# A change to a kernel

A Trainium2 kernel in raw Bass. Each change is traced through the code before it is run; then its result is given, and at the end why.

## The inputs

From the reference program:

~~~python
kernel_name = 'mk_macaron_d1_jaxref_r8_4bf8b1'
~~~

The reference program's inputs, by name, type and shape:

~~~text
L0_attn_x: float32 [4, 512, 256]
L0_attn_Wq: float32 [256, 256]
L0_attn_bq: float32 [256]
L0_attn_Wk: float32 [256, 256]
L0_attn_bk: float32 [256]
L0_attn_Wv: float32 [256, 256]
L0_attn_bv: float32 [256]
L0_attn_Wo: float32 [256, 256]
L0_attn_bo: float32 [256]
L0_ffn_Wg: float32 [8, 256, 256]
L0_ffn_Wu: float32 [8, 256, 256]
L0_ffn_Wd: float32 [8, 256, 256]
L0_ffn_Wr: float32 [256, 8]
L0_ffn_temperature: float32 [1]
~~~

## The kernel

This version passes the check below. Parts that the changes do not touch are left out, as marked.

~~~python
import concourse.bass as bass
from concourse import mybir
from contextlib import ExitStack
F32 = mybir.dt.float32
F32R = mybir.dt.float32r
BF16 = mybir.dt.bfloat16
I32 = mybir.dt.int32
ALU = mybir.AluOpType
ACT = mybir.ActivationFunctionType
AX = mybir.AxisListType
P = 128
BATCH, T, D = 4, 512, 256
E, F = 8, 256
H = 16
HD = D // H
KT = D // P
FT = F // P
NT = BATCH * T // P
QT = T // P
EPS = 1e-5
# ... lines 21 to 24 left out
RSQRT_SEED = float(0x5F3759DF)
CB = E * FT
NBLOCK = 2 * BATCH
NCH = NBLOCK * CB
LAG = 2
NG, NA = 3, 3
NHID, NHT = 3, 2
NWB, NWD, NSTAGE, NST = 2, 2, 3, 3
GH = 4
GR = H // GH
HT = T // 2
HM = P // HD
Q_PARTS = (0, 0, 0, 1, 1, 2)
K_PARTS = (0, 1, 2, 0, 1, 0)
KROWS = len(Q_PARTS) * HD
SROWS = KROWS + 2
LAYOUT = [[(0, 0, 0)], [(1, 0, 0)], [(0, 1, 0), (0, 3, 384)], [(1, 1, 0), (1, 3, 384)],
          [(0, 2, 0), (1, 2, 256)]]
WHERE = {(h, j): (k, c) for k, row in enumerate(LAYOUT) for h, j, c in row}
# ... lines 44 to 52 stand in the diff
    def __init__(self, eng, sem):
        self.eng, self.sem, self.count = eng, sem, 0
    def __call__(self, ins):
        self.count += 1
        ins.then_inc(self.sem, 1)
        self.eng.wait_ge(self.sem, self.count)
M0, PERIOD = 27.1, 4.55
def schedule():
    at = []
    def put(t, *items):
        at.extend((t, it) for it in items)
    for n in range(NCH):
# ... lines 65 to 72 left out
        put(n + 0.85, ("hi", n))
        put(n + 1.35, ("lo", n))
    for q in range(NBLOCK):
# ... lines 76 to 110 stand in the diff
        put(max(2 * m - 1.7, wt_at[m // E] + 0.35), ("wb", m))
        if m >= E:
            put(2 * m + 0.1, ("wdl", m))
# ... lines 114 to 121 stand in the diff
            put(head + 2.3 * f, ("x", b, f))
            for u in range(4):
                put(head + 2.3 * f + 0.5 + 0.4 * u, ("qk", b, f, u))
# ... lines 125 to 149 left out
        for before, it in zip(uses, uses[NA:]):
# ... lines 151 to 156 left out
                break
    return [(x, it) for it, x in t.items()]
# ... lines 159 to 165 stand in the diff
}
def order_of(at, engine):
# ... lines 168 to 175 stand in the diff
            return ctx.enter_context(nc.sbuf_tensor(name, shape, dt))
        def sem(name):
            return ctx.enter_context(nc.semaphore(name))
# ... lines 179 to 181 left out
            return nc.dram_tensor(name, shape, dt, kind="Internal").ap()
        at = schedule()
# ... lines 184 to 189 stand in the diff
                if it[2] in latest:
                    XN_BEFORE[it] = latest[it[2]]
                latest[it[2]] = ("xt" if it[0] == "ln" else "x",) + it[1:]
        x_res = sb("x_res", [P, NT, D])
# ... lines 194 to 196 left out
        wa = sb("wa", [P, 4, KT, 2 * D], F32R)
        wr = sb("wr", [P, KT, 2 * E], F32R)
        temp = sb("temp", [P, 1])
# ... lines 200 to 208 stand in the diff
        stats = sb("stats", [P, NT, 6])
        mv = sb("mv", [P, NT, 2])
# ... lines 211 to 217 stand in the diff
        hid = [sb(f"hid{i}", [P, T]) for i in range(NHID)]
        ht_hi = [sb(f"ht_hi{i}", [P, T], F32R) for i in range(NHT)]
        ht_lo = [sb(f"ht_lo{i}", [P, T], F32R) for i in range(NHT)]
        wb = [sb(f"wb{i}", [P, T]) for i in range(NWB)]
        wt = sb("wt", [QT * E, P])
# ... lines 223 to 225 left out
        zone = sb("zone", [P, QT, E])
        ndist = sb("ndist", [P, QT, E])
        near = sb("near", [P, 2, QT, E])
# ... lines 229 to 235 left out
        k_st = sb("k_st", [P, NST, GH, T], BF16)
# ... lines 237 to 239 left out
        junk = sb("junk", [P, NA, T], BF16)
        mx = [sb(f"mx{i}", [P, GH * QT]) for i in range(2)]
# ... lines 242 to 247 stand in the diff
        x2_lo = sb("x2_lo", [P, KT, T], F32R)
        parts = [sb(f"parts{i}", [P, 3, HT], BF16) for i in range(2)]
        rest = sb("rest", [P, HT])
        def over(name, shape, dt, at):
            return nc.alloc_sbuf_tensor_at(name, shape, dt, offset=at)
        ct_hi = [over(f"ct_hi{i}", [P, KT, HT], F32R, x2_at + 2048 * i) for i in range(2)]
# ... lines 254 to 262 stand in the diff
        wts_dram = dram("wts_rows", (NBLOCK, E, QT, P), F32)
        wd_dram = dram("wd_parts", (E, P, FT * 2 * D), F32)
        qk_dram = dram("qk_parts", (BATCH, 2 * KT, 3, P, T), BF16)
        x_in = [sem(f"x_in{b}") for b in range(BATCH)]
        small_in = sem("small_in")
        stage_in = [sem(f"stage_in{i}") for i in range(NSTAGE)]
        consts = sem("consts")
# ... lines 270 to 273 left out
        a_hi = sem("a_hi")
# ... lines 275 to 281 stand in the diff
        gu_full = sem("gu_full")
        gu_free = sem("gu_free")
        tanh_done = sem("tanh_done")
        hw_done = sem("hw_done")
# ... lines 286 to 291 stand in the diff
        st_done = sem("st_done")
# ... lines 293 to 296 left out
        te_done = sem("te_done")
# ... lines 298 to 304 stand in the diff
        qk_m = sem("qk_m")
        qk_l = sem("qk_l")
        qk_st = [sem(f"qk_st{i}") for i in range(2)]
        st_ld = [sem(f"st_ld{i}") for i in range(NST)]
# ... lines 309 to 313 left out
        out_sem = sem("out_sem")
        def full(it):
            return USE[it] + 1
        def rbank(it):
            return ra[USE[it] % NA]
        def emptied(it):
            return ra_free[USE[it] % NA], USE[it] // NA + 1
        def loads_of(n, ring, first):
            return sum(1 for k in range(first, n + 1) if k % ring == n % ring)
        with nc.Block() as block:
            @block.tensor
            def _(pe):
# ... lines 326 to 329 left out
                for it in PE_ORDER:
# ... lines 331 to 354 left out
                    if kind == "d":
# ... lines 356 to 365 left out
                        w_hi, w_lo = wd[m % NWD][:, f, 0:D], wd[m % NWD][:, f, D:2 * D]
                        b_ = dn[i // 2][:, i % 2 * D:(i % 2 + 1) * D]
                        h_hi, h_lo = (h[n % NHT][:, i * P:(i + 1) * P] for h in (ht_hi, ht_lo))
                        mm(b_, h_hi, w_hi, start=k == 0 and i % 2 == 0, stop=False, skip_group_check=True)
                        mm(b_, h_hi, w_lo, start=False, stop=False, skip_group_check=True)
# ... lines 371 to 376 stand in the diff
                            pe.wait_ge(ln_done, 2 * (2 * it[1] + m + 1))
                        else:
                            pe.wait_ge(aln_done, 2 * (2 * it[1] + m + 1))
                        for i in range(2):
                            for c in range(KT):
                                last = transpose(o[:, (2 * c + i) * P:(2 * c + i + 1) * P],
# ... lines 383 to 398 left out
                    if kind == "qk":
# ... lines 400 to 404 left out
                        for c in range(KT):
                            w_hi, w_lo = (wa[:, w, c, s * D + m * P:s * D + (m + 1) * P] for s in range(2))
                            mm(o[:, 0:HT], w_hi, x2_hi[:, c, tok], start=c == 0, stop=False)
                            mm(o[:, 0:HT], w_hi, x2_lo[:, c, tok], start=False, stop=False)
                            last = mm(o[:, 0:HT], w_lo, x2_hi[:, c, tok], start=False, stop=c == KT - 1)
                        last.then_inc(ra_full, 1)
                    if kind in ("v", "wo"):
                        w = 2 if kind == "v" else 3
# ... lines 413 to 428 stand in the diff
                        G, hh, i = b * GR + g, s // QT, s % QT
                        if s == 0:
                            pe.wait_ge(st_ld[G % NST], 32 * len(Q_PARTS) * (G // NST + 1))
                        mm(o[:, 0:(i + 1) * P], q_st[0:KROWS, G % NST, hh, i * P:(i + 1) * P],
                           k_st[0:KROWS, G % NST, hh, 0:(i + 1) * P], start=True, stop=True).then_inc(ra_full, 1)
                    if kind == "mt":
                        G = it[1] * GR + it[2]
                        pe.wait_ge(*emptied(("max", it[1], it[2], GH * QT - 1)))
                        transpose(o[0:GH * QT, 0:P], mx[G % 2][:, :]).then_inc(ra_full, 1)
                    if kind == "exp":
# ... lines 439 to 445 stand in the diff
                            hh = 2 * pr + hp
                            last = mm(o[:, c:c + T - j * P], k_st[0:SROWS, G % NST, hh, j * P:(j + 1) * P],
                                      q_st[0:SROWS, G % NST, hh, j * P:T], start=True, stop=True)
                        last.then_inc(ra_full, 1)
                    if kind == "pv":
                        b, g = it[1:]
                        G = b * GR + g
# ... lines 453 to 466 left out
                    if kind == "t2":
                        b, p = it[1:]
                        pe.wait_ge(*emptied(("t1", b, GR - 1)))
                        for i in range(2):
                            for c in range(KT):
                                last = transpose(o[:, (2 * c + i) * P:(2 * c + i + 1) * P],
                                                 cn[:, 2 * p + i, c * P:(c + 1) * P])
                        last.then_inc(ra_full, 1)
            @block.scalar
            def _(act):
                act.dma_start(stage_r[:, :, :], A["Wr"].rearrange("(k p) e -> p k e", p=P)).then_inc(small_in, 16)
# ... lines 478 to 484 stand in the diff
                for it in ACT_ORDER:
                    kind = it[0]
                    if kind in RING:
                        o, freed = rbank(it), ra_free[USE[it] % NA]
# ... lines 489 to 499 stand in the diff
                        nc.scalar.activation(wgu_hi[:, e, :, :], stage[e % NSTAGE][:, :, 0:2 * F],
                                             ACT.Copy).then_inc(g_hi, 1)
# ... lines 502 to 508 left out
                    if kind == "sa":
# ... lines 510 to 512 left out
                        for w in range(2):
                            ins = nc.scalar.activation(wa[:, 2 * k + w, :, 0:D], stage[i][:, :, w * D:(w + 1) * D],
                                                       ACT.Copy)
# ... lines 516 to 525 stand in the diff
                            ins = normalise(xn[m][:, i, :], b * QT + 2 * m + i)
                            ins.then_inc(ln_done if kind == "ln" else aln_done, 1)
                    if kind == "xt":
                        q, m = it[1:]
                        nc.scalar.activation(xt_hi[q % 2][:, :, m * HT:(m + 1) * HT],
                                             o[:, :].rearrange("p (c t) -> p c t", c=KT),
# ... lines 532 to 538 stand in the diff
                        nc.scalar.activation(near[:, 0, :, :], ndist[:, :, :], ACT.Exp, scale=1.0 / 0.1)
                        nc.scalar.activation(near[:, 1, :, :], ndist[:, :, :], ACT.Exp, scale=1.0 / 0.3).then_inc(te_done, 1)
                    if kind == "wt":
                        q = it[1]
# ... lines 543 to 548 stand in the diff
                        if n >= NHID:
                            act.wait_ge(lo_done, n - NHID + 1)
                        nc.scalar.activation(hid[n % NHID][:, :], gu[2 * n % NG][:, :], ACT.Tanh,
                                             scale=0.5).then_inc(tanh_done, 1)
# ... lines 553 to 564 left out
                    if kind == "qk":
                        b, f, u = it[1:]
                        k, bias = b * 8 + f * 4 + u, (bq, bk)[u % 2]
                        if k >= 2:
                            act.wait_ge(qk_st[k % 2], 16 * (k // 2))
                        nc.scalar.activation(parts[k % 2][:, 0, :], o[:, 0:HT], ACT.Identity,
                                             bias=bias[:, u // 2:u // 2 + 1]).then_inc(qk_h, 1)
                    if kind == "ql":
                        b, f, u = it[1:]
                        k = b * 8 + f * 4 + u
                        act.wait_ge(*emptied(("qk", b, f, u)))
# ... lines 576 to 582 stand in the diff
                                                   o[:, :].rearrange("p (i h c) -> p i h c", i=2, c=HD), ACT.Copy)
                        ins.then_inc(freed, 1)
                    if kind == "mt":
                        G = it[1] * GR + it[2]
# ... lines 587 to 589 left out
                    if kind == "mx":
                        G = it[1] * GR + it[2]
# ... lines 592 to 609 left out
                    if kind == "t2":
# ... lines 611 to 613 left out
                        nc.scalar.activation(ct_hi[p][:, :, :], o[:, :].rearrange("p (c t) -> p c t", c=KT),
                                             ACT.Copy).then_inc(chi_done, 1)
            @block.vector
            def _(dve):
                link = Chain(dve, own)
# ... lines 619 to 647 stand in the diff
                    link(nc.vector.tensor_tensor(eq[a3], eq[a3], rev[a3], ALU.mult))
                    link(nc.vector.tensor_reduce(out=top[:, :], in_=eq[a3], axis=AX.X, op=ALU.max))
                def route_piece(q, k):
                    if k == 0:
# ... lines 652 to 654 left out
                        nc.vector.scalar_tensor_tensor(out=ndist[a3], in0=inh[a3], scalar=-1.0, in1=inh[a3],
                                                       op0=ALU.mult, op1=ALU.min).then_inc(nd_done, 1)
                        link(nc.vector.scalar_tensor_tensor(out=zone[a3], in0=th[a3], scalar=2.0 * LOWER - 1.0, in1=zone[a3],
# ... lines 658 to 681 stand in the diff
                            dve.wait_ge(ra_full, full(("wt", q - 1)))
                        nc.vector.scalar_tensor_tensor(out=wts[:, :, :].rearrange("p e i -> p i e"), in0=zone[a3],
                                                       scalar=0.25, in1=wide(sums[:, 3, :]), op0=ALU.mult,
                                                       op1=ALU.mult).then_inc(wts_done, 1)
                for it in DVE_ORDER:
                    kind = it[0]
                    if kind in RING:
                        o, freed = rbank(it), ra_free[USE[it] % NA]
                    if kind == "small":
# ... lines 691 to 702 stand in the diff
                        nc.vector.tensor_tensor(wgu_lo[:, e, :, :], stage[e % NSTAGE][:, :, 0:2 * F],
# ... lines 704 to 709 left out
                    if kind == "sa":
# ... lines 711 to 713 left out
                        for w in range(2):
# ... lines 715 to 733 stand in the diff
                        dve.wait_ge(xhi_done, 2 * q + m + 1)
                        nc.vector.tensor_tensor(xt_lo[q % 2][:, :, half], o[:, :].rearrange("p (c t) -> p c t", c=KT),
                                                f32(xt_hi[q % 2][:, :, half]), ALU.subtract).then_inc(freed, 1)
# ... lines 737 to 748 left out
                    if kind == "h":
# ... lines 750 to 753 left out
                        nc.vector.tensor_tensor(tb, tb, gu[(2 * n + 1) % NG][:, :], ALU.mult).then_inc(gu_free, 1)
# ... lines 755 to 762 stand in the diff
                        b, f = it[1:]
                        dve.wait_ge(x2hi_done, 2 * b + f + 1)
                        half = slice(f * HT, (f + 1) * HT)
                        nc.vector.tensor_tensor(x2_lo[:, :, half], o[:, :].rearrange("p (c t) -> p c t", c=KT),
                                                f32(x2_hi[:, :, half]), ALU.subtract).then_inc(freed, 1)
                    if kind == "qk":
                        b, f, u = it[1:]
                        k, bias = b * 8 + f * 4 + u, (bq, bk)[u % 2]
# ... lines 771 to 782 left out
                    if kind == "max":
# ... lines 784 to 790 stand in the diff
                                                       accum_out=mx[(b * GR + g) % 2][:, s:s + 1]).then_inc(freed, 1)
                    if kind == "mt":
                        dve.wait_ge(mh_done, it[1] * GR + it[2] + 1)
                        nc.vector.tensor_tensor(mp[:, 1, :], o[0:GH * QT, 0:P], mp[:, 0, :], ALU.subtract).then_inc(freed, 1)
# ... lines 795 to 804 left out
                    if kind == "t2":
                        dve.wait_ge(chi_done, 2 * it[1] + it[2] + 1)
                        nc.vector.tensor_tensor(ct_lo[it[2]][:, :, :], o[:, :].rearrange("p (c t) -> p c t", c=KT),
                                                f32(ct_hi[it[2]][:, :, :]), ALU.subtract).then_inc(freed, 1)
# ... lines 809 to 814 stand in the diff
            def _(pool):
                chain = Chain(pool, consts)
# ... lines 817 to 838 stand in the diff
                        tb = hid[n % NHID][:, :]
                        pool.wait_ge(gu_free, 2 * n + 2)
                        pool.wait_ge(wb_ld[m % NWB], 16 * (m // NWB + 1))
# ... lines 842 to 854 left out
            def _(sp):
                for it in SP_ORDER:
# ... lines 857 to 884 left out
                    if kind == "wdl":
                        m = it[1]
                        e = m % E
                        sp.wait_ge(wd_st[e % NWD], 16 * (e // NWD + 1))
                        if m - NWD < E:
                            sp.wait_ge(wd_st[(m - NWD) % NWD], 16 * ((m - NWD) // NWD + 1))
# ... lines 891 to 905 stand in the diff
                        b, f, u = it[1:]
                        k = b * 8 + f * 4 + u
                        sp.wait_ge(qk_l, k + 1)
                        sp.dma_start(qk_dram[b, u, :, :, f * HT:(f + 1) * HT].rearrange("c p t -> p c t"),
                                     parts[k % 2][:, :, :]).then_inc(qk_st[k % 2], 16)
                    if kind == "st":
# ... lines 912 to 918 left out
                        for w, (stack, parts_of) in enumerate(((q_st, Q_PARTS), (k_st, K_PARTS))):
                            for j, part in enumerate(parts_of):
                                sp.dma_start(stack[j * HD:(j + 1) * HD, G % NST, :, :],
                                             qk_dram[b, 2 * m + w, part][heads, :].rearrange("(h f) t -> f h t", f=HD)
                                             ).then_inc(st_ld[G % NST], 16)
# ... lines 924 to 933 stand in the diff
    from concourse.bass_utils import run_bass_kernel_spmd
    def raw(name):
        return np.asarray(inputs["L0_" + name])
    def row(name):
        return np.ascontiguousarray(np.broadcast_to(raw(name)[None, :], (P, raw(name).shape[0])))
    arrays = {
# ... lines 940 to 946 left out
        "WkT": np.ascontiguousarray(raw("attn_Wk").T),
        "WvT": np.ascontiguousarray(raw("attn_Wv").T),
# ... lines 949 to 955 stand in the diff
         for n, a in arrays.items()}
    out = nc.dram_tensor("out_x", (BATCH * T, D), F32, kind="ExternalOutput").ap()
# ... lines 958 to 960 left out
~~~

## The check

Each version is built for the chip and then run in the instruction-level simulator with its race detector on. The run must end, and the outputs must be finite and agree with the reference within bounds. A version can fail by a data race, a semaphore race, a deadlock, NaN or inf, wrong values, a read of memory that it has not written, or a refusal by the build. The simulator fills memory that was never written with NaN and refuses most reads of bytes that still belong to an earlier tile. The race detector takes semaphore waits and drains, with what follows from them, as order. Queue order serves between TensorE's matmuls and transposes, except in the row-tile case below; on another engine it does not order a compute instruction's write after an earlier compute instruction's read, whatever the distance. It also counts as data races, when nothing orders them, two engines on one PSUM bank and 32-partition quadrant, reads included; two matmuls from different row tiles of one tiling mode into one bank and quadrant; and two Pool instructions in which different Q7 cores both read or both write the same 16 partitions, the cores being counted from each operand's start partition. A wait on an engine's compute instruction covers its earlier compute instructions. Most reads of SBUF or PSUM bytes last written under another tensor's name are refused, padding included.

## Change 1, to the kernel above

~~~diff
--- before.py
+++ after.py
@@ -44,9 +44,10 @@
 PB = len(LAYOUT)
 GB = 2 * PB
 MASKS = 3
-CONSTS = 9
-ROUTE_PIECES = 5
-RSTD_PIECES = 4
+CONSTS = 7
+ROUTE_PIECES = 8
+NEWTON = 3
+STATS_OF = [(0, 1), (1, BATCH)] + 2 * [(b, b + 1) for b in range(BATCH)]
 def f32(ap):
     return ap.bitcast(F32)
 class Chain:
@@ -76,35 +77,49 @@
         put(CB * (q + 1) + LAG - 1 + 0.95, ("add", q))
     for e in range(E):
         put(2 * e - 7.5 if e else -20, ("ld", e))
-        put(2 * e - 3.0 if e else -8.6, ("sg", e))
+        put(2 * e - 3.0 if e else -9.45, ("sg", e))
         put(2 * e + 0.05 if e >= NWD else 2 * e - 2.02, ("sd", e))
         put(2 * e + 0.2, ("wds", e))
     for k in range(2):
         put(2 * (E + k) - 5.5, ("la", k))
         put(2 * (E + k) - 1.0, ("sa", k))
-    for b, t in enumerate((-21, -6.0, -1.0, 3.0)):
+    for b, t in enumerate((-21, -6.0, 0.9, 1.8)):
         put(t, ("ldx", b))
-    wt_at = {0: 1.0}
-    put(-9.4, ("small",))
+    wt_at = {0: 0.8}
+    put(-9.35, ("small",))
+    put(17.8, ("bias",))
     put(-9.3, ("ln", 0, 0), ("ln", 0, 1))
     put(-9.2, ("xt", 0, 0), ("xt", 0, 1))
     put(-8.3, ("z", 0))
-    put(1.0, ("wt", 0))
-    for k in range(RSTD_PIECES):
-        put(-9.5, ("rstd", 0, k))
+    put(0.8, ("wt", 0))
+    put(-9.52, ("stats", 0, 0))
+    put(-9.51, ("stats", 0, 1))
+    put(-9.5, ("var", 0))
+    put(-9.49, ("newton", 0, 0))
+    put(-9.48, ("newton", 0, 1))
+    for j in range(6):
+        put(3.6 + 0.2 * j, ("stats", 1, j))
+    put(4.9, ("var", 1))
+    put(5.1, ("newton", 1, 0))
+    put(5.4, ("newton", 1, 1))
     for k in range(ROUTE_PIECES):
-        put(-7.9 + 0.1 * k, ("route", 0, k))
+        put(-7.9 + 0.05 * k, ("route", 0, k))
     for q in range(1, NBLOCK):
         start = CB * (q - 1) + {4: 2.2, 6: 6.8, 7: 8.2}.get(q, 5.0)
-        for k in range(RSTD_PIECES):
-            put(start + 0.25 * k, ("rstd", q, k))
+        if q >= BATCH:
+            s = q - BATCH + 2
+            put(start, ("stats", s, 0))
+            put(start + 0.2, ("stats", s, 1))
+            put(start + 0.4, ("var", s))
+            put(start + 0.6, ("newton", s, 0))
+            put(start + 0.85, ("newton", s, 1))
         put(start + 1.2, ("ln", q, 0))
         put(start + 1.4, ("ln", q, 1))
         put(start + 2.0, ("xt", q, 0))
         put(start + 2.4, ("xt", q, 1))
         put(start + 3.0, ("z", q))
         for k in range(ROUTE_PIECES):
-            put(start + 3.75 + 0.35 * k, ("route", q, k))
+            put(start + 3.75 + 0.23 * k, ("route", q, k))
         wt_at[q] = start + 5.8
         put(wt_at[q], ("wt", q))
     for m in range(NBLOCK * E):
@@ -114,8 +129,14 @@
     for b in range(BATCH):
         meet = [M0 + PERIOD * (b * GR + g) for g in range(GR + 1)]
         head = meet[0] - (9.8 if b else 7.65)
-        for k in range(RSTD_PIECES):
-            put(head - 1.4 + 0.25 * k, ("arstd", b, k))
+        s = BATCH + 2 + b
+        put(head - 1.4, ("stats", s, 0))
+        put(head - 1.2, ("stats", s, 1))
+        put(head - 1.1, ("var", s))
+        put(head - 0.95, ("newton", s, 0))
+        put(head - 0.7, ("newton", s, 1))
+        for m in range(2):
+            put(head + 3.0 + 2.0 * m, ("xb", b, m))
         put(head - 0.4, ("aln", b, 0))
         put(head - 0.2, ("aln", b, 1))
         for f in range(2):
@@ -159,7 +180,7 @@
 DELAY = {
     "act": {"t": 0.19, "hi": 0.34, "xt": 0.12, "x": 0.12, "route": -0.25, "wt": 0.08, "qk": 0.14, "ql": 0.16, "v": 0.45,
             "max": 0.0, "mt": 0.08, "exp": 0.06, "pv": 0.48, "t2": 0.12},
-    "dve": {"t": 0.32, "h": 0.19, "add": 0.07, "xt": 0.25, "x": 0.25, "z": 0.38, "qk": 0.26, "ql": 0.26, "max": 0.05,
+    "dve": {"bias": 0.2, "t": 0.32, "h": 0.19, "add": 0.07, "xt": 0.25, "x": 0.25, "z": 0.38, "qk": 0.26, "ql": 0.26, "max": 0.05,
             "mt": 0.2, "t1": 0.12, "t2": 0.24, "wo": 0.4},
     "pool": {"exp": 0.2},
     "sp": {"wt": 0.2, "ql": 0.4, "add": 0.3},
@@ -168,8 +189,8 @@
     late = DELAY.get(engine, {})
     return [it for _, it in sorted(((t + late.get(it[0], 0.0), it) for t, it in at), key=lambda x: x[0])]
 LAST = {k: "act" for k in ("wt", "v", "exp", "pv")} | {
-    k: "dve" for k in ("xt", "x", "z", "qk", "max", "mt", "t1", "t2", "wo")}
-RING = ("xt", "z", "wt", "x", "qk", "v", "max", "mt", "exp", "pv", "t1", "t2", "wo")
+    k: "dve" for k in ("bias", "xt", "x", "z", "qk", "max", "mt", "t1", "t2", "wo")}
+RING = ("bias", "xt", "z", "wt", "x", "qk", "v", "max", "mt", "exp", "pv", "t1", "t2", "wo")
 def build(nc, A, out):
     with ExitStack() as ctx:
         def sb(name, shape, dt=F32):
@@ -184,6 +205,10 @@
         PE_ORDER, ACT_ORDER, DVE_ORDER, POOL_ORDER, SP_ORDER = (
             order_of(at, e) for e in ("pe", "act", "dve", "pool", "sp"))
         USE = {it: k for k, it in enumerate(it for it in PE_ORDER if it[0] in RING)}
+        ends = [it[1] for it in POOL_ORDER if it[0] == "newton" and it[2] == 1]
+        STATS_DONE = {("ln", q): ends.index(min(q, 1) if q < BATCH else q - BATCH + 2) + 1 for q in range(NBLOCK)}
+        STATS_DONE |= {("aln", b): ends.index(BATCH + 2 + b) + 1 for b in range(BATCH)}
+        VAR_DONE = {it[1]: k + 1 for k, it in enumerate(it for it in DVE_ORDER if it[0] == "var")}
         XN_BEFORE, latest = {}, {}
         for it in ACT_ORDER:
             if it[0] in ("ln", "aln"):
@@ -200,9 +225,8 @@
         half_rt = sb("half_rt", [P, 1])
         bq = sb("bq", [P, KT])
         bk = sb("bk", [P, KT])
-        rows = sb("rows", [2, 2, D], F32R)
-        ones = sb("ones", [2, P], F32R)
-        sel = sb("sel", [2, 1])
+        bv = sb("bv", [P, KT])
+        bias_all = sb("bias_all", [P, D])
         ident = sb("ident", [P, P])
         rev = sb("rev", [P, QT, E])
         mask = sb("mask", [P, T], BF16)
@@ -211,7 +235,7 @@
         var = sb("var", [P, NT])
         rstd = sb("rstd", [P, NT])
         shift = sb("shift", [P, NT])
-        ntmp = sb("ntmp", [P, QT])
+        ntmp = sb("ntmp", [P, NT])
         xn = [sb(f"xn{i}", [P, 2, D]) for i in range(2)]
         xt_hi = [sb(f"xt_hi{i}", [P, KT, T], F32R) for i in range(2)]
         xt_lo = [sb(f"xt_lo{i}", [P, KT, T], F32R) for i in range(2)]
@@ -242,6 +266,7 @@
         mp = sb("mp", [GH * QT, 2, P], BF16)
         cx = sb("cx", [P, T])
         rec = sb("rec", [P, QT * GH])
+        cn_at = nc.sbuf_base
         cn = sb("cn", [P, QT, D])
         x2_at = nc.sbuf_base
         x2_hi = sb("x2_hi", [P, KT, T], F32R)
@@ -254,9 +279,9 @@
         ct_lo = [over(f"ct_lo{i}", [P, KT, HT], F32R, x2_at + 4096 + 2048 * i) for i in range(2)]
         stage = [over(f"stage{i}", [P, KT, 3 * D], F32, probs_at + 6144 * i) for i in range(NSTAGE)]
         stage_r = over("stage_r", [P, KT, E], F32, x2_at + 5120)
-        rows_in = over("rows_in", [2, 2, D], F32, x2_at)
-        rows_hi = over("rows_hi", [2, 2, D], F32R, x2_at + 2048)
-        ones_f = over("ones_f", [2, P], F32, x2_at + 4096)
+        bv_hi = over("bv_hi", [P, KT, P], F32R, cn_at)
+        bv_lo = over("bv_lo", [P, KT, P], F32R, cn_at + 1024)
+        minus = over("minus", [96, 2 * NST * GH * T // 96], BF16, x2_at)
         gu = [bank(f"gu{i}") for i in range(NG)]
         dn = [bank(f"dn{i}") for i in range(2)]
         ra = [bank(f"ra{i}") for i in range(NA)]
@@ -275,7 +300,13 @@
         a_lo = sem("a_lo")
         r_hi = sem("r_hi")
         r_lo = sem("r_lo")
-        rows_done = sem("rows_done")
+        rt_done = sem("rt_done")
+        minus_in = sem("minus_in")
+        bv_done = sem("bv_done")
+        bias_done = sem("bias_done")
+        var_done = sem("var_done")
+        newton = sem("newton")
+        xb_done = sem("xb_done")
         wd_st = [sem(f"wd_st{i}") for i in range(NWD)]
         wd_ld = [sem(f"wd_ld{i}") for i in range(NWD)]
         wb_ld = [sem(f"wb_ld{i}") for i in range(NWB)]
@@ -286,6 +317,7 @@
         hi_done = sem("hi_done")
         lo_done = sem("lo_done")
         down_done = sem("down_done")
+        half_done = sem("half_done")
         x_done = sem("x_done")
         ra_full = sem("ra_full")
         ra_free = [sem(f"ra_free{i}") for i in range(NA)]
@@ -298,7 +330,6 @@
         wts_done = sem("wts_done")
         w_st = sem("w_st")
         own = sem("own")
-        ast_done = sem("ast_done")
         aln_done = sem("aln_done")
         x2hi_done = sem("x2hi_done")
         qk_h = sem("qk_h")
@@ -371,6 +402,8 @@
                         last = mm(b_, h_lo, w_hi, start=False, stop=k == CB - 1, skip_group_check=True)
                         if i == QT - 1:
                             last.then_inc(down_done, 1)
+                        if k == CB - 1 and i == 1:
+                            last.then_inc(half_done, 1)
                     if kind in ("xt", "x"):
                         m = it[2]
                         if kind == "xt":
@@ -413,16 +446,23 @@
                         hi, lo = (x2_hi, x2_lo) if kind == "v" else (ct_hi[it[2]], ct_lo[it[2]])
                         if kind == "wo":
                             pe.wait_ge(*emptied(("t2",) + it[1:]))
-                        pe.wait_ge(rows_done, 2)
                         for i in range(2):
                             first = it[2] * HT if kind == "v" else 0
                             b_, tok = o[:, i * D:(i + 1) * D], slice(first + i * P, first + (i + 1) * P)
-                            mm(b_, ones[:, :], rows[:, w - 2, :], start=True, stop=False)
                             for c in range(KT):
                                 w_hi, w_lo = wa[:, w, c, 0:D], wa[:, w, c, D:2 * D]
-                                mm(b_, hi[:, c, tok], w_hi, start=False, stop=False)
+                                mm(b_, hi[:, c, tok], w_hi, start=c == 0, stop=False)
                                 mm(b_, hi[:, c, tok], w_lo, start=False, stop=False)
                                 last = mm(b_, lo[:, c, tok], w_hi, start=False, stop=c == KT - 1)
+                        last.then_inc(ra_full, 1)
+                    if kind == "bias":
+                        pe.wait_ge(bv_done, 2)
+                        pe.wait_ge(a_lo, 2)
+                        for c in range(KT):
+                            w_hi, w_lo = wa[:, 3, c, 0:D], wa[:, 3, c, D:2 * D]
+                            mm(o[:, 0:D], bv_hi[:, c, :], w_hi, start=c == 0, stop=False)
+                            mm(o[:, 0:D], bv_hi[:, c, :], w_lo, start=False, stop=False)
+                            last = mm(o[:, 0:D], bv_lo[:, c, :], w_hi, start=False, stop=c == KT - 1)
                         last.then_inc(ra_full, 1)
                     if kind == "max":
                         b, g, s = it[1:]
@@ -439,7 +479,7 @@
                         b, g, r = it[1:]
                         G, pr = b * GR + g, r // PB
                         if r == 0 and G == 0:
-                            pe.wait_ge(consts, CONSTS)
+                            pe.wait_ge(minus_in, 32)
                         if r == 0:
                             pe.wait_ge(mx_ld[G % NST], 32 * (G // NST + 1))
                         for hp, j, c in LAYOUT[r % PB]:
@@ -478,7 +518,8 @@
                 act.dma_start(temp[:, :], A["temp"]).then_inc(small_in, 16)
                 act.dma_start(bq[:, :], A["bq"]).then_inc(small_in, 16)
                 act.dma_start(bk[:, :], A["bk"]).then_inc(small_in, 16)
-                act.dma_start(rows_in[:, :, :], A["rows"]).then_inc(small_in, 16)
+                act.dma_start(bv[:, :], A["bv"]).then_inc(small_in, 16)
+                act.dma_start(bias_all[:, :], A["bo"]).then_inc(small_in, 16)
                 def normalise(dst, t):
                     return nc.scalar.activation(dst, x_res[:, t, :], ACT.Identity, scale=rstd[:, t:t + 1],
                                                 bias=shift[:, t:t + 1])
@@ -489,11 +530,17 @@
                     if kind in ("xt", "wt", "x", "qk", "v", "mt", "exp", "pv", "t2"):
                         act.wait_ge(ra_full, full(it))
                     if kind == "small":
-                        act.wait_ge(small_in, 80)
+                        act.wait_ge(small_in, 96)
                         nc.scalar.activation(wr[:, :, 0:E], stage_r[:, :, :], ACT.Copy).then_inc(r_hi, 1)
-                        nc.scalar.activation(rows_hi[:, :, :], rows_in[:, :, :], ACT.Copy).then_inc(r_hi, 1)
-                        act.wait_ge(consts, 3)
-                        nc.scalar.activation(ones[:, :], ones_f[:, :], ACT.Copy).then_inc(rows_done, 1)
+                        act.wait_ge(consts, CONSTS)
+                        for c in range(2):
+                            act.dma_start(k_st[KROWS + c:KROWS + c + 1, :, :, :].rearrange("a s h t -> a (s h t)"),
+                                          minus[48 * c:48 * (c + 1), :]).then_inc(minus_in, 16)
+                    if kind == "bias":
+                        act.wait_ge(consts, 2)
+                        for c in range(KT):
+                            ins = nc.scalar.activation(bv_hi[:, c, :], ident[:, :], ACT.Identity, scale=0.0, bias=bv[:, c:c + 1])
+                        ins.then_inc(bv_done, 1)
                     if kind == "sg":
                         e = it[1]
                         act.wait_ge(stage_in[e % NSTAGE], 48 * (e // NSTAGE + 1))
@@ -516,10 +563,7 @@
                         ins.then_inc(a_hi, 1)
                     if kind in ("ln", "aln"):
                         b, m = it[1] % BATCH, it[2]
-                        if kind == "ln":
-                            act.wait_ge(st_done, it[1] + 1)
-                        else:
-                            act.wait_ge(ast_done, b + 1)
+                        act.wait_ge(st_done, STATS_DONE[it[:2]])
                         if it in XN_BEFORE:
                             act.wait_ge(ra_full, full(XN_BEFORE[it]))
                         for i in range(2):
@@ -532,7 +576,7 @@
                                              ACT.Copy).then_inc(xhi_done, 1)
                     if kind == "route" and it[2] == 0:
                         act.wait_ge(*emptied(("z", it[1])))
-                        act.wait_ge(rows_done, 2)
+                        act.wait_ge(rt_done, 1)
                         nc.scalar.activation(th[:, :, :], z[:, :, :], ACT.Tanh, scale=half_rt[:, 0:1]).then_inc(th_done, 1)
                     if kind == "route" and it[2] == 1:
                         act.wait_ge(nd_done, it[1] + 1)
@@ -543,6 +587,14 @@
                         if q > 0:
                             act.wait_ge(w_st, 16 * q)
                         nc.scalar.activation(wt[:, :], o[0:QT * E, 0:P], ACT.Copy).then_inc(freed, 1)
+                        if q == 0:
+                            act.wait_ge(*emptied(it))
+                            act.dma_start(wts_dram[q].rearrange("e i t -> (e i) t"), wt[:, :]).then_inc(w_st, 16)
+                    if kind == "wb" and it[1] < NWB:
+                        m = it[1]
+                        act.wait_ge(w_st, 16)
+                        act.dma_start(wb[m][:, :], wts_dram[0, m].rearrange("i t -> (i t)").unsqueeze(0).to_broadcast([P, T])
+                                      ).then_inc(wb_ld[m], 16)
                     if kind == "t":
                         n = it[1]
                         act.wait_ge(gu_full, 2 * n + 1)
@@ -576,7 +628,7 @@
                         nc.scalar.activation(parts[k % 2][:, 1, :], rest[:, :], ACT.Copy).then_inc(qk_m, 1)
                     if kind == "v":
                         b, f = it[1:]
-                        act.wait_ge(consts, 8)
+                        act.wait_ge(consts, 6)
                         if b > 0:
                             act.wait_ge(ra_full, full(("pv", b - 1, GR - 1)))
                         ins = nc.scalar.activation(vf[:, 2 * f:2 * f + 2, :, 0:HD],
@@ -619,29 +671,6 @@
                 a3 = (slice(None),) * 3
                 def wide(ap):
                     return ap.unsqueeze(2).to_broadcast([P, QT, E])
-                def rstd_piece(b, k):
-                    tile = slice(b * QT, (b + 1) * QT)
-                    y, v, tmp = rstd[:, tile], var[:, tile], ntmp[:, :]
-                    if k < 2:
-                        for t in range(b * QT + 2 * k, b * QT + 2 * k + 2):
-                            ins = nc.vector.bn_stats(stats[:, t, :], x_res[:, t, :])
-                        link(ins)
-                    if k == 1:
-                        for t in range(b * QT, (b + 1) * QT):
-                            ins = nc.vector.bn_aggr(mv[:, t, :], stats[:, t, :])
-                        link(ins)
-                    if k == 2:
-                        link(nc.vector.tensor_scalar(v, mv[:, tile, 1], EPS, None, ALU.add))
-                        link(nc.vector.tensor_scalar(y.bitcast(I32), v.bitcast(I32), -0.5, RSQRT_SEED, ALU.mult, ALU.add))
-                    for _ in range((0, 0, 1, 2)[k]):
-                        link(nc.vector.tensor_tensor(tmp, y, v, ALU.mult))
-                        link(nc.vector.scalar_tensor_tensor(out=tmp, in0=tmp, scalar=-0.5, in1=y, op0=ALU.mult,
-                                                            op1=ALU.mult))
-                        link(nc.vector.scalar_tensor_tensor(out=y, in0=tmp, scalar=1.5, in1=y, op0=ALU.add,
-                                                            op1=ALU.mult))
-                    if k == 3:
-                        return nc.vector.scalar_tensor_tensor(out=shift[:, tile], in0=mv[:, tile, 0], scalar=-1.0, in1=y,
-                                                              op0=ALU.mult, op1=ALU.mult)
                 def best(vals):
                     link(nc.vector.tensor_reduce(out=top[:, :], in_=vals, axis=AX.X, op=ALU.max))
                     link(nc.vector.tensor_tensor(eq[a3], vals, wide(top[:, :]), ALU.is_equal))
@@ -658,24 +687,27 @@
                                                             op0=ALU.is_ge, op1=ALU.mult))
                     if k == 1:
                         best(ndist[a3])
+                    if k == 2:
                         link(nc.vector.tensor_tensor(pick[a3], rev[a3], wide(top[:, :]), ALU.is_equal))
                         link(nc.vector.scalar_tensor_tensor(out=second[a3], in0=pick[a3], scalar=MASKED, in1=ndist[a3],
                                                             op0=ALU.mult, op1=ALU.add))
-                    if k == 2:
+                    if k == 3:
                         best(second[a3])
+                    if k == 4:
+                        dve.wait_ge(te_done, q + 1)
+                        nc.vector.tensor_tensor(near[:, 0, :, :], near[:, 0, :, :], zone[a3], ALU.mult)
                         link(nc.vector.tensor_tensor(eq[a3], rev[a3], wide(top[:, :]), ALU.is_equal))
                         link(nc.vector.tensor_tensor(pick[a3], pick[a3], eq[a3], ALU.add))
-                    if k == 3:
-                        dve.wait_ge(te_done, q + 1)
-                        nc.vector.tensor_tensor(near[:, 0, :, :], near[:, 0, :, :], zone[a3], ALU.mult)
                         link(nc.vector.tensor_tensor(near[:, 1, :, :], near[:, 1, :, :], pick[a3], ALU.mult))
+                    if k == 5:
                         link(nc.vector.tensor_reduce(out=sums[:, 0:2, :], in_=near[:, :, :, :], axis=AX.X, op=ALU.add))
                         link(nc.vector.tensor_scalar(sums[:, 2, :], sums[:, 0, :], 1e-8, None, ALU.is_lt))
-                    if k == 4:
+                    if k == 6:
                         nc.vector.tensor_tensor(pick[a3], near[:, 1, :, :], wide(sums[:, 2, :]), ALU.mult)
                         link(nc.vector.tensor_tensor(sums[:, 3, :], sums[:, 1, :], sums[:, 2, :], ALU.mult))
                         nc.vector.tensor_tensor(zone[a3], near[:, 0, :, :], pick[a3], ALU.add)
                         link(nc.vector.tensor_tensor(sums[:, 3, :], sums[:, 3, :], sums[:, 0, :], ALU.add))
+                    if k == 7:
                         link(nc.vector.tensor_scalar(sums[:, 3, :], sums[:, 3, :], 1e-8, None, ALU.max))
                         link(nc.vector.reciprocal(sums[:, 3, :], sums[:, 3, :]))
                         if q > 0:
@@ -691,12 +723,17 @@
                         dve.wait_ge(r_hi, 1)
                         nc.vector.tensor_tensor(wr[:, :, E:2 * E], stage_r[:, :, :], f32(wr[:, :, 0:E]),
                                                 ALU.subtract).then_inc(r_lo, 1)
-                        dve.wait_ge(r_hi, 2)
-                        dve.wait_ge(consts, 5)
-                        link(nc.vector.scalar_tensor_tensor(out=rows[:, :, :], in0=f32(rows_hi[:, :, :]), scalar=sel[:, 0:1],
-                                                            in1=rows_in[:, :, :], op0=ALU.mult, op1=ALU.add))
+                        dve.wait_ge(consts, 3)
                         link(nc.vector.reciprocal(half_rt[:, :], temp[:, :]))
-                        nc.vector.tensor_scalar(half_rt[:, :], half_rt[:, :], 0.5, None, ALU.mult).then_inc(rows_done, 1)
+                        nc.vector.tensor_scalar(half_rt[:, :], half_rt[:, :], 0.5, None, ALU.mult).then_inc(rt_done, 1)
+                    if kind == "bias":
+                        dve.wait_ge(bv_done, 1)
+                        for c in range(KT):
+                            ins = nc.vector.tensor_scalar(bv_lo[:, c, :], f32(bv_hi[:, c, :]), -1.0, bv[:, c:c + 1], ALU.mult,
+                                                          ALU.add)
+                        ins.then_inc(bv_done, 1)
+                        dve.wait_ge(ra_full, full(it))
+                        nc.vector.tensor_tensor(bias_all[:, :], o[:, 0:D], bias_all[:, :], ALU.add).then_inc(freed, 1)
                     if kind == "sg":
                         e = it[1]
                         dve.wait_ge(g_hi, e + 1)
@@ -715,19 +752,28 @@
                             ins = nc.vector.tensor_tensor(wa[:, 2 * k + w, :, D:2 * D], stage[i][:, :, w * D:(w + 1) * D],
                                                           f32(wa[:, 2 * k + w, :, 0:D]), ALU.subtract)
                         ins.then_inc(a_lo, 1)
-                    if kind in ("rstd", "arstd"):
-                        q, k = it[1:]
-                        b = q % BATCH
-                        if k == 0 and kind == "rstd" and q < BATCH:
+                    if kind == "stats":
+                        k, j = it[1:]
+                        first = STATS_OF[k][0] * QT + 2 * j
+                        b = first // QT
+                        if k < 2 and j % 2 == 0:
                             dve.wait_ge(x_in[b], 16)
-                        if k == 0 and kind == "rstd" and q >= BATCH:
+                        if 2 <= k < BATCH + 2 and j == 0:
                             dve.wait_ge(*emptied(("wo", b, 0)))
                             dve.wait_ge(*emptied(("wo", b, 1)))
-                        if k == 0 and kind == "arstd":
+                        if k >= BATCH + 2 and j == 0:
                             dve.wait_ge(x_done, 2 * b + 2)
-                        ins = rstd_piece(b, k)
-                        if ins is not None:
-                            ins.then_inc(st_done if kind == "rstd" else ast_done, 1)
+                        for t in range(first, first + 2):
+                            ins = nc.vector.bn_stats(stats[:, t, :], x_res[:, t, :])
+                        link(ins)
+                    if kind == "var":
+                        tile = slice(STATS_OF[it[1]][0] * QT, STATS_OF[it[1]][1] * QT)
+                        for t in range(tile.start, tile.stop):
+                            ins = nc.vector.bn_aggr(mv[:, t, :], stats[:, t, :])
+                        link(ins)
+                        link(nc.vector.tensor_scalar(var[:, tile], mv[:, tile, 1], EPS, None, ALU.add))
+                        nc.vector.tensor_scalar(rstd[:, tile].bitcast(I32), var[:, tile].bitcast(I32), -0.5, RSQRT_SEED,
+                                                ALU.mult, ALU.add).then_inc(var_done, 1)
                     if kind == "xt":
                         q, m = it[1:]
                         half = slice(m * HT, (m + 1) * HT)
@@ -755,8 +801,8 @@
                     if kind == "add":
                         q = it[1]
                         b = q % BATCH
-                        dve.wait_ge(down_done, CB * (q + 1))
                         for m in range(2):
+                            dve.wait_ge(*((half_done, q + 1) if m == 0 else (down_done, CB * (q + 1))))
                             xt = x_res[:, b * QT + 2 * m:b * QT + 2 * m + 2, :].rearrange("p i d -> p (i d)")
                             nc.vector.tensor_tensor(xt, dn[m][:, :], xt, ALU.add).then_inc(x_done, 1)
                     if kind == "x":
@@ -784,7 +830,7 @@
                         b, g, s = it[1:]
                         w = (s % QT + 1) * P
                         if b + g + s == 0:
-                            dve.wait_ge(consts, 7)
+                            dve.wait_ge(consts, 5)
                         dve.wait_ge(ra_full, full(it))
                         nc.vector.tensor_tensor_reduce(out=junk[:, USE[it] % NA, 0:w], in0=o[:, 0:w], in1=mask[:, T - w:T], scale=1.0,
                                                        scalar=-3.0e38, op0=ALU.add, op1=ALU.max,
@@ -809,6 +855,7 @@
                     if kind == "wo":
                         b, p = it[1:]
                         xt = x_res[:, b * QT + 2 * p:b * QT + 2 * p + 2, :].rearrange("p i d -> p (i d)")
+                        dve.wait_ge(xb_done, 2 * b + p + 1)
                         dve.wait_ge(ra_full, full(it))
                         nc.vector.tensor_tensor(xt, o[:, :], xt, ALU.add).then_inc(freed, 1)
             @block.gpsimd
@@ -817,22 +864,40 @@
                 chain(nc.gpsimd.memset(ident[:, :], 0.0))
                 chain(nc.gpsimd.affine_select(out=ident[:, :], in_=ident[:, :], compare_op=ALU.not_equal, fill=1.0, base=0,
                                               pattern=[[-1, P]], channel_multiplier=1))
-                chain(nc.gpsimd.memset(ones_f[:, :], 1.0))
-                chain(nc.gpsimd.iota(sel[:, :], pattern=[[0, 1]], base=0, channel_multiplier=-1,
-                                     allow_small_or_imprecise_dtypes=True))
                 chain(nc.gpsimd.iota(rev[:, :, :], pattern=[[0, QT], [-1, E]], base=E, channel_multiplier=0,
                                      allow_small_or_imprecise_dtypes=True))
                 chain(nc.gpsimd.memset(mask[:, :], 0.0))
                 chain(nc.gpsimd.affine_select(out=mask[:, T - P:T], in_=mask[:, T - P:T], compare_op=ALU.is_ge, fill=MASKED,
                                               base=0, pattern=[[-1, P]], channel_multiplier=1))
                 chain(nc.gpsimd.memset(vf[:, :, :, HD:2 * HD], 1.0))
-                chain(nc.gpsimd.memset(k_st[KROWS:SROWS, :, :, :], -1.0))
+                chain(nc.gpsimd.memset(minus[:, :], -1.0))
                 assert chain.count == CONSTS
                 def keep_causal(view, n):
                     nc.gpsimd.affine_select(out=view, in_=view, compare_op=ALU.is_ge, fill=0.0, base=0,
                                             pattern=[[0, n], [1, P]], channel_multiplier=-1).then_inc(mk_done, 1)
+                link = Chain(pool, newton)
                 for it in POOL_ORDER:
                     kind = it[0]
+                    if kind == "newton":
+                        k, half = it[1:]
+                        tile = slice(STATS_OF[k][0] * QT, STATS_OF[k][1] * QT)
+                        y, v, tmp = rstd[:, tile], var[:, tile], ntmp[:, tile]
+                        pool.wait_ge(var_done, VAR_DONE[k])
+                        for _ in range((2, 1)[half]):
+                            link(nc.gpsimd.tensor_tensor(tmp, y, v, ALU.mult))
+                            link(nc.gpsimd.tensor_tensor(tmp, tmp, y, ALU.mult))
+                            link(nc.gpsimd.tensor_scalar(tmp, tmp, -0.5, 1.5, ALU.mult, ALU.add))
+                            link(nc.gpsimd.tensor_tensor(y, tmp, y, ALU.mult))
+                        if half == 1:
+                            link(nc.gpsimd.tensor_tensor(tmp, mv[:, tile, 0], y, ALU.mult))
+                            nc.gpsimd.tensor_scalar(shift[:, tile], tmp, -1.0, None, ALU.mult).then_inc(st_done, 1)
+                    if kind == "xb":
+                        b, m = it[1:]
+                        xt = x_res[:, b * QT + 2 * m:b * QT + 2 * m + 2, :]
+                        pool.wait_ge(aln_done, 2 * (2 * b + m + 1))
+                        pool.wait_ge(*emptied(("bias",)))
+                        nc.gpsimd.tensor_tensor(xt, xt, bias_all[:, :].unsqueeze(1).to_broadcast([P, 2, D]),
+                                                ALU.add).then_inc(xb_done, 1)
                     if kind == "hi":
                         n = it[1]
                         m = n // FT
@@ -891,15 +956,14 @@
                         sp.wait_ge(down_done, FT * (m - NWD + 1))
                         sp.dma_start(f32(wd[m % NWD][:, :, :]).rearrange("p f d -> p (f d)"), wd_dram[e]
                                      ).then_inc(wd_ld[m % NWD], 16)
-                    if kind == "wt":
+                    if kind == "wt" and it[1] > 0:
                         q = it[1]
                         sp.wait_ge(*emptied(it))
                         sp.dma_start(wts_dram[q].rearrange("e i t -> (e i) t"), wt[:, :]).then_inc(w_st, 16)
-                    if kind == "wb":
+                    if kind == "wb" and it[1] >= NWB:
                         m = it[1]
                         sp.wait_ge(w_st, 16 * (m // E + 1))
-                        if m >= NWB:
-                            sp.wait_ge(hw_done, FT * (m - NWB + 1))
+                        sp.wait_ge(hw_done, FT * (m - NWB + 1))
                         src = wts_dram[m // E, m % E].rearrange("i t -> (i t)").unsqueeze(0).to_broadcast([P, T])
                         sp.dma_start(wb[m % NWB][:, :], src).then_inc(wb_ld[m % NWB], 16)
                     if kind == "ql":
@@ -924,10 +988,11 @@
                     if kind == "add" and it[1] >= BATCH:
                         q = it[1]
                         b = q % BATCH
-                        sp.wait_ge(x_done, 2 * q + 2)
-                        sp.dma_start(out[b * T:(b + 1) * T, :].rearrange("(i p) d -> p i d", p=P),
-                                     x_res[:, b * QT:(b + 1) * QT, :]).then_inc(out_sem, 16)
-                sp.wait_ge(out_sem, 16 * BATCH)
+                        for m in range(2):
+                            sp.wait_ge(x_done, 2 * q + m + 1)
+                            sp.dma_start(out[b * T + m * HT:b * T + (m + 1) * HT, :].rearrange("(i p) d -> p i d", p=P),
+                                         x_res[:, b * QT + 2 * m:b * QT + 2 * m + 2, :]).then_inc(out_sem, 16)
+                sp.wait_ge(out_sem, 32 * BATCH)
 def kernel(**inputs):
     import numpy as np
     import concourse.bacc as bacc
@@ -949,7 +1014,8 @@
         "WoT": np.ascontiguousarray(raw("attn_Wo").T),
         "bq": np.ascontiguousarray(raw("attn_bq").reshape(KT, P).T),
         "bk": np.ascontiguousarray(raw("attn_bk").reshape(KT, P).T),
-        "rows": np.ascontiguousarray(np.broadcast_to(np.stack([raw("attn_bv"), raw("attn_bo")])[None], (2, 2, D))),
+        "bv": np.ascontiguousarray(raw("attn_bv").reshape(KT, P).T),
+        "bo": row("attn_bo"),
     }
     nc = bacc.Bacc("TRN2", target_bir_lowering=False, num_devices=1, dynamic_dma_scratch_size=1024)
     A = {n: nc.dram_tensor("in_" + n, a.shape, mybir.dt.from_np(a.dtype), kind="ExternalInput").ap()
~~~

### Trace

1. Hunks in order.
   - Constants: CONSTS 7, eight route pieces, STATS_OF.
   - Schedule: stats/var/newton/xb/bias items, new times.
   - DELAY, LAST and RING gain "bias".
   - STATS_DONE and VAR_DONE tables.
   - `rows`, `ones`, `sel` go; `bv`, `bias_all` come; ntmp widens to NT.
   - Overlays: `bv_hi`/`bv_lo` at cn_at, `minus` at x2_at.
   - Semaphores rt_done, minus_in, bv_done, bias_done, var_done, newton, xb_done, half_done.
   - PE: half_done, v/wo without the rows matmul, a bias item, exp waits on minus_in.
   - ACT: six small loads, two `minus` DMAs, bias copies, the first wt store and two wb loads.
   - DVE: rstd pieces become stats and var, route is re-cut, bias added, add uses half_done, wo waits xb_done.
   - Pool: constants, newton, xb.
   - SP: wt/wb conditions, split output store.
   - Host: bv and bo arrays.

2. Do the constant counts match? The chain is ident memset 1, ident select 2, rev 3, mask memset 4, mask select 5, vf 6, minus 7. ACT bias waits 2, DVE small 3, max 5, v 6, ACT small 7. Each number names the right producer.

3. Small loads: stage_r, temp, bq, bk, bv and bias_all make 6*16 = 96, as `act.wait_ge(small_in, 96)` asks. DVE reads temp after `r_hi` 1, which follows that wait. rt_done reaches 1 and ACT waits 1. Closed.

4. Statistics. STATS_OF is [(0,1),(1,4),(0,1)..(3,4),(0,1)..(3,4)]. For k=1, first = 4+2j, so j=0 gives b=1, j=2 gives b=2, j=4 gives b=3, each waiting its own x_in. For k=2, j=0 waits both wo evacuations of batch 0. For k=6, j=0 waits x_done 2. The aggregate follows a link. Pool waits `VAR_DONE[k]`, counted in DVE order, and st_done is counted in Pool order. ACT maps ln of q=1..3 to index 1, q=4 to index 2, aln b=0 to 6. These agree.

5. Newton arithmetic: tmp = y*v, then *y, then 1.5-0.5*tmp, then y*tmp. Two rounds plus one give the former three. shift = -mean*y. The last Pool op reads tmp and has no Pool wait. Can a later newton write those bytes unordered? Slices for k=0 and k=1 are disjoint; k=6 rewrites tile 0, but its var_done follows DVE's x_done wait, which follows the block's matmuls, ln on ACT and st_done. The same path orders DVE's rewrites of mv and rstd. Closed. All operands are SBUF, legal for Pool.

6. half_done. dn[0] takes i=0,1 and dn[1] takes i=2,3. At k=CB-1 the i==1 matmul increments, after the last write of dn[0]; DVE m=0 waits q+1. The output store waits 2q+1 and 2q+2, and eight stores give 128 = 32*4. Sound.

7. Bias. ctx rows are normalised, so bv passes through Wo, and bias_all = bo + bv*Wo. PE waits bv_done 2 and a_lo 2; ACT's copies precede DVE's low parts. `sa` for k=1 stands at 17, before 17.8. bv_hi/bv_lo take 2048 of cn's 4096 bytes. DVE waits ra_full before its evacuation, so its later t1 writes follow PE's reads. Pool xb waits aln_done and the bias evacuation; wo waits xb_done 2b+p+1. The statistics reads precede xb through var_done and ln. Values and order hold.

8. Route pieces: top from k=1 is read in k=2; k=3 overwrites it and k=4 reads it. te_done precedes the near products. The unlinked product on near[:,0] is followed by linked ones before k=5 reads it. Closed.

9. First weights: ACT stores wt for q=0 after emptied, incrementing w_st to 16, then both wb loads wait 16. In ACT order wt is at 0.88 and wb at 1.15, so no self-wait. SP keeps q>=1 and m>=2, where m=2 waits hw_done FT*1. ACT wt q=1 waits w_st 16 before overwriting. No cycle shows.

10. `minus`. Shape is [96, 2*3*4*512/96] = [96,128] BF16, 256 bytes per partition at x2_at. Halves of 48*128 = 6144 elements match one k_st row, 3*4*512. Rows 96 and 97 are written under k_st's name, and PE waits `minus_in` 32 before the first exp. So the data read is ordered after the write. Source and destination views differ in shape with equal counts; nothing printed settles whether that is refused.

11. Who may overwrite `minus` while the DMAs read it? x2_hi is [P, KT, T] F32R at x2_at, bytes 0..4095, so its c=0 columns 0..63 lie on `minus`. ACT writes x2_hi in item ("x",0,0), near 19.45, after PE's transposes of xn. Which wait orders the two DMA reads before it? The completion semaphore is minus_in, new in this version, and its only wait is PE's:
   `if r == 0 and G == 0: pe.wait_ge(minus_in, 32)`
   That is at exp, whose inputs k_st come from qk, which read x2_hi. The wait therefore lies after the write. The left-out ACT "x" lines are unchanged and cannot name minus_in.

12. Does another path close it? ACT issued the DMAs, but issue is not completion. ACT later waits w_st for a DMA from the same queue; the Trainium skill's DMA page says completion is not FIFO per issuing engine, so that wait does not cover the minus DMAs. small_in and consts precede them. DVE's and PE's chains to x(0,0) never touch minus_in. The removed rows_in at the same address was a DMA destination waited through small_in, so this source read is a new kind of access there. The write after read remains unordered.

13. Weighing: newton, bias, half_done and first weights all close. The shape question in step 10 stays open but weak. The fault met first should be the detector reporting ACT's x2_hi write against the DMA read of `minus`, on every schedule, although in time the DMAs finish far earlier. The remaining doubt is whether the detector lets a later DMA on ACT's queue order an earlier one. The forecast is a data race.

Verdict before the run: it fails with a data race (chance of passing: 30 in 100).

### Result

The version passed the check. It also gave the right result on a Trainium2 chip.

## Why change 1 passed

A near version deadlocked:

~~~text
DeadlockException: Deadlock detected!
simulate(): machine quiescent with 21 timeline(s) still parked — deadlock:
  Core 0: ACT waits for PL, PL waits for ACT.
  Core 0: ACT is stuck at I-5919 (Activation, kernel.py:610): hw_done (Sem133) is 0 and must be >= 1. PL I-9843 (TensorT
~~~

From that version to this one:

~~~diff
--- before.py
+++ after.py
@@ -86,5 +86,5 @@
     for b, t in enumerate((-21, -6.0, 0.9, 1.8)):
         put(t, ("ldx", b))
-    wt_at = {0: 1.0}
+    wt_at = {0: 0.8}
     put(-9.35, ("small",))
     put(17.8, ("bias",))
@@ -92,5 +92,5 @@
     put(-9.2, ("xt", 0, 0), ("xt", 0, 1))
     put(-8.3, ("z", 0))
-    put(1.0, ("wt", 0))
+    put(0.8, ("wt", 0))
     put(-9.52, ("stats", 0, 0))
     put(-9.51, ("stats", 0, 1))
~~~

The fragile place is ACT's new duty to load the first weight rows: `if kind == "wb" and it[1] < NWB:`. Pool's product waits for that load, `pool.wait_ge(wb_ld[m % NWB], 16 * (m // NWB + 1))`, and ACT's `hi` copy needs Pool's product. On ACT's in-order stream, `wb` 0 must therefore precede `hi` 0.

`("hi", 0)` stands at 0.85 + 0.34 = 1.19. With `wt_at = {0: 0.8}`, both first loads sort at 0.8 + 0.35 = 1.15, after `wt` at 0.88, so the margin is 0.04. With 1.0 they sorted at 1.35, behind `hi` 0. The near run shows this: ACT is stuck at Activation I-5919 because `hw_done` "is 0 and must be >= 1", while PL waits for ACT. That Activation is likely `hi` 0. The first changed line moves the loads. The second moves `wt` itself earlier with them. The deciding rule comes from the code's sort and waits, and the message confirms it.

The reused bytes of `minus` are also safe. ACT's later `act.wait_ge(w_st, 16)` waits on a store of 32 partitions, which uses 16 engines on the same queue. By the DMA page, a later descriptor's completion means that earlier ones on that engine and queue have finished reading. That the detector uses this path is likely, not shown.

The trace in hindsight. Step 12 went wrong: "completion is not FIFO per issuing engine, so that wait does not cover the minus DMAs". That warning concerns a later DMA on fewer engines. The `wt` store has QT * E = 32 rows, so it runs on all 16 engines. The same page says that earlier descriptors in a queue have finished reading once a later one completes, and ACT waits for the full 16 before it reaches `x`. The hazard on `minus` is a write after a read, so finished reading is enough. Step 13's "on every schedule" falls with it, and the passing version does not have this fault.

Step 9 computed 0.88 and 1.15 correctly, and its "No cycle shows" is true of this version, but it rested only on the `w_st` waits and on SP's `hw_done` wait for m=2. It never set 1.15 against `hi` 0 at 1.19, nor followed `wb_ld` through Pool to `hw_done`. The printed `put(n + 0.85, ("hi", n))` and the DELAY entry "hi": 0.34 would have shown how narrow the margin is.

To carry over. When a load moves onto an engine that also consumes what the load leads to, compute both sort positions and confirm that the load comes first. For a write over a DMA's source, check whether a fully awaited later DMA on the same queue and the same engines already covers the read.
